# A change to a kernel

A Trainium2 kernel in raw Bass. Each change is traced through the code before it is run; then its result is given, and at the end why.

## The reference

~~~python
import numpy as np
import jax
import jax.numpy as jnp
def _softmax(x, axis=-1):
    return jax.nn.softmax(x, axis=axis)
def _gelu(x):
    return jax.nn.gelu(x, approximate=True)
def _silu(x):
    return jax.nn.silu(x)
def _sigmoid(x):
    return jax.nn.sigmoid(x)
def _layernorm(x, axis=-1, eps=1e-05):
    m = jnp.mean(x, axis=axis, keepdims=True)
    v = jnp.var(x, axis=axis, keepdims=True)
    return (x - m) / jnp.sqrt(v + eps)
def _scatter_add(tgt, idx, src, axis=0):
    return tgt.at[idx].add(src)
def _segment_sum(src, seg, n):
    return jax.ops.segment_sum(src, seg, n)
kernel_name = 'mk_rec_standalone_d1_rec_r8_d40e78'
def setup_inputs(seed: int=0):
    np.random.seed(seed)
    _w = jnp.asarray
    def _rec_inputs():
        import jax
        import jax.numpy as jnp
        _rk = jax.random.key(seed)
        r_inputs = -0.000612844 + 1.00049 * jax.random.normal(jax.random.fold_in(_rk, 1), (512, 50, 32), jnp.float32)
        return r_inputs
    r_inputs = _rec_inputs()
    def _L0_rec_setup():
        import jax, jax.numpy as jnp
        import numpy as np
        key = jax.random.key(seed)
        k1, k2 = jax.random.split(key)
        B, F, E = (256, 50, 32)
        inputs = jax.random.normal(k1, (B, F, E), dtype=jnp.float32)
        limit = np.sqrt(6.0 / (E + E)).astype(np.float32)
        bilinear_kernel = jax.random.uniform(k2, (F, E, E), dtype=jnp.float32, minval=-limit, maxval=limit)
        return {'inputs': inputs, 'bilinear_kernel': bilinear_kernel, 'field_size': F, 'embedding_size': E}
    _L0_rec_all = _L0_rec_setup()
    _L0_rec_in = {k: v for k, v in _L0_rec_all.items() if k in ('bilinear_kernel',)}
    del _L0_rec_all
    return {'r_inputs': r_inputs, 'L0_rec_bilinear_kernel': _L0_rec_in['bilinear_kernel']}
def reference(r_inputs, L0_rec_bilinear_kernel):
    import jax
    import jax.numpy as jnp
    def _L0_rec_ref(inputs, bilinear_kernel, field_size, embedding_size):
        import jax, jax.numpy as jnp
        import numpy as np
        x = jnp.reshape(inputs, (-1, field_size, embedding_size))
        proj = jnp.einsum('bfe,feg->bfg', x, bilinear_kernel)
        out = proj[:, :, None, :] * x[:, None, :, :]
        B = x.shape[0]
        return out.reshape(B, field_size * field_size, embedding_size)
    y = _L0_rec_ref(r_inputs, L0_rec_bilinear_kernel, 50, 32)
    return y
_drawn_inputs = setup_inputs
def setup_inputs(seed=0):
    import zlib
    import numpy as np
    out = dict(_drawn_inputs(seed))
    spreads = {}
    factors = {}
    for name, (base, spread) in spreads.items():
        noise = np.random.default_rng([zlib.crc32(name.encode()), seed]).standard_normal(out[name].shape)
        drawn = base * np.exp(spread * noise) if base else spread * noise
        out[name] = jnp.asarray(drawn.astype(out[name].dtype))
    for name, factor in factors.items():
        out[name] = (out[name] * factor).astype(out[name].dtype)
    return out
~~~

## The kernel

This version passes the check below.

~~~python
import concourse.bass as bass
from concourse import mybir
from contextlib import ExitStack
P = 128
RING = 27
GROUP = 4
LOTS = ([4] * 12 + [2]) * 4
FIRST_LOTS = 2
BANKS = 6
IN_FLIGHT = 8
CHUNKS = [2, 2, 2, 5, 7, 9] + [9] * 19 + [2]
LOTS_PER_TILE = 13
POOL_LOTS = [1, 4, 9, 22, 35]
TURN_LOTS = [7, 8, 10, 11]
def spans(counts):
    at = 0
    for n in counts:
        yield at, at + n
        at += n
def field_products_kernel(nc: bass.Bass, x: bass.AP, w: bass.AP, out: bass.AP):
    fp32 = mybir.dt.float32
    ALU = mybir.AluOpType
    B, F, E = x.shape
    TILES = B // P
    ROW = F * E
    FIELDS = TILES * F
    HEAD = ROW // 2
    FIRST = FIRST_LOTS * GROUP
    lots = list(spans(LOTS))
    chunks = list(spans(CHUNKS))
    assert TILES * P == B and lots[-1][1] == FIELDS and chunks[-1][1] == FIELDS
    assert all(a // RING == (b - 1) // RING for a, b in chunks)
    pool_fields = [f for n in POOL_LOTS for f in range(*lots[n])]
    cuts = sorted({a for a, _ in lots} | {a for a, _ in chunks} | set(range(0, FIELDS, F)) | {FIELDS})
    pieces = [(a, b) for a, b in zip(cuts, cuts[1:]) if a not in pool_fields]
    pieces_until = [sum(e <= b for _, e in pieces) for b in range(FIELDS + 1)]
    pool_until = [sum(f < b for f in pool_fields) for b in range(FIELDS + 1)]
    lot_of = [n for n, (a, b) in enumerate(lots) for _ in range(a, b)]
    chunk_of = [c for c, (a, b) in enumerate(chunks) for _ in range(a, b)]
    def times_stored(c):
        return 16 * (c // IN_FLIGHT + 1)
    x_rows = x.rearrange("(p t) f e -> p (t f e)", p=P)
    w_rows = w.rearrange("f e g -> e f g")
    out_rows = out.rearrange("(p t) q e -> p (t q e)", p=P)
    with ExitStack() as ctx:
        def sb(name, shape):
            return ctx.enter_context(nc.sbuf_tensor(name, shape, fp32, align_bytes=256))
        def ps(name, shape):
            return ctx.enter_context(nc.psum_tensor(name, shape, fp32))
        def sem(name):
            return ctx.enter_context(nc.semaphore(name))
        ring = sb("ring", [P, RING * ROW])
        x_sb = sb("x_sb", [P, TILES * ROW])
        w_sb = sb("w_sb", [P, ROW])
        turned = sb("turned", [P, LOTS_PER_TILE * P])
        w_first = turned[0:E, 0:FIRST * E]
        ident = turned[:, FIRST * E:FIRST * E + P]
        xT = turned[:, FIRST * E + P:FIRST * E + 3 * P]
        proj_sb = sb("proj_sb", [P, 2 * GROUP * E])
        xT_ps = ps("xT_ps", [P, 2 * 512])
        proj_ps = ps("proj_ps", [P, BANKS * 512])
        x_head_loaded = sem("x_head_loaded")
        x_tile_loaded = sem("x_tile_loaded")
        x_rest_loaded = sem("x_rest_loaded")
        w_first_loaded = sem("w_first_loaded")
        w_zero = sem("w_zero")
        w_first_zero = sem("w_first_zero")
        w_copied = sem("w_copied")
        w_loaded = sem("w_loaded")
        ident_zero = sem("ident_zero")
        ident_ready = sem("ident_ready")
        transposed = sem("transposed")
        x_turned = sem("x_turned")
        xT_ready = sem("xT_ready")
        projected = sem("projected")
        filled = sem("filled")
        proj_copied = sem("proj_copied")
        pool_filled = sem("pool_filled")
        stored = [sem(f"stored{s}") for s in range(IN_FLIGHT)]
        turned_lots = turned[:, :].rearrange("e (n b) -> e n b", b=P)
        w_fields = w_sb[:, :].rearrange("e (f g) -> e f g", g=E)
        w_first_fields = w_first.rearrange("e (f g) -> e f g", g=E)
        with nc.Block() as block:
            @block.sync
            def _(sp):
                sp.dma_start(x_sb[:, 0:HEAD], x_rows[:, 0:HEAD]).then_inc(x_head_loaded, 16)
                sp.dma_start(x_sb[:, HEAD:ROW], x_rows[:, HEAD:ROW]).then_inc(x_tile_loaded, 16)
                sp.dma_start(x_sb[:, ROW:TILES * ROW], x_rows[:, ROW:TILES * ROW]).then_inc(x_rest_loaded, 16)
                sp.wait_ge(w_zero, 2)
                for i in range(GROUP):
                    sp.dma_start(w_fields[i * E:(i + 1) * E, FIRST + i:F:GROUP, :],
                                  w_rows[:, FIRST + i:F:GROUP, :]).then_inc(w_loaded, 16)
                for c, (a, b) in enumerate(chunks):
                    if c >= IN_FLIGHT:
                        sp.wait_ge(stored[c % IN_FLIGHT], times_stored(c - IN_FLIGHT))
                    if pieces_until[b] > pieces_until[a]:
                        sp.wait_ge(filled, pieces_until[b])
                    if pool_until[b] > pool_until[a]:
                        sp.wait_ge(pool_filled, pool_until[b])
                    slot = a % RING
                    sp.dma_start(out_rows[:, a * ROW:b * ROW],
                                 ring[:, slot * ROW:(slot + b - a) * ROW]).then_inc(stored[c % IN_FLIGHT], 16)
                for c in range(len(chunks) - IN_FLIGHT, len(chunks)):
                    sp.wait_ge(stored[c % IN_FLIGHT], times_stored(c))
            @block.gpsimd
            def _(pool):
                nc.gpsimd.memset(w_sb[:, HEAD:ROW], 0.0).then_inc(w_zero, 1)
                nc.gpsimd.memset(ident, 0.0).then_inc(ident_zero, 1)
                pool.wait_ge(ident_zero, 1)
                nc.gpsimd.affine_select(out=ident, in_=ident, compare_op=ALU.not_equal, fill=1.0,
                                        base=0, pattern=[[-1, P]], channel_multiplier=1).then_inc(ident_ready, 1)
                pool.wait_ge(x_head_loaded, 16)
                pool.wait_ge(x_tile_loaded, 16)
                for k, f in enumerate(pool_fields):
                    if f == pool_fields[2 * GROUP]:
                        pool.wait_ge(x_rest_loaded, 16)
                    pool.wait_ge(proj_copied, k // GROUP + 1)
                    if f >= RING:
                        c = chunk_of[f - RING]
                        pool.wait_ge(stored[c % IN_FLIGHT], times_stored(c))
                    slot = f % RING
                    x_col = (f // F) * ROW
                    proj_col = k % (2 * GROUP) * E
                    nc.gpsimd.tensor_tensor(
                        out=ring[:, slot * ROW:(slot + 1) * ROW].rearrange("p (j e) -> p j e", e=E),
                        in0=x_sb[:, x_col:x_col + ROW].rearrange("p (j e) -> p j e", e=E),
                        in1=proj_sb[:, proj_col:proj_col + E].rearrange("p (a g) -> p a g", a=1)
                        .to_broadcast([P, F, E]),
                        op=ALU.mult).then_inc(pool_filled, 1)
            @block.vector
            def _(dve):
                nc.vector.memset(w_sb[:, 0:FIRST * E], 0.0).then_inc(w_first_zero, 1)
                nc.vector.memset(w_sb[:, FIRST * E:HEAD], 0.0).then_inc(w_zero, 1)
                dve.wait_ge(w_first_zero, 1)
                dve.wait_ge(w_first_loaded, 16)
                for i in range(GROUP):
                    nc.vector.tensor_copy(out=w_fields[i * E:(i + 1) * E, i:FIRST:GROUP, :],
                                          in_=w_first_fields[:, i:FIRST:GROUP, :]).then_inc(w_copied, 1)
                def turn(t, quarter):
                    rows = slice(quarter * E, (quarter + 1) * E)
                    x_fields = x_sb[rows, t * ROW:(t + 1) * ROW].rearrange("p (f e) -> p f e", e=E)
                    for i in range(GROUP):
                        n = len(range(i, F, GROUP))
                        nc.vector.transpose(out=turned_lots[i * E:(i + 1) * E, 0:n, rows],
                                            in_=x_fields[:, i:F:GROUP, :]).then_inc(x_turned, 1)
                dve.wait_ge(x_head_loaded, 16)
                dve.wait_ge(x_tile_loaded, 16)
                freed = 0
                for a, b in pieces:
                    if a == F:
                        dve.wait_ge(x_rest_loaded, 16)
                    while b > RING and freed <= chunk_of[b - 1 - RING]:
                        dve.wait_ge(stored[freed % IN_FLIGHT], times_stored(freed))
                        freed += 1
                    n = lot_of[a]
                    dve.wait_ge(projected, n + 1)
                    fields = b - a
                    slot = a % RING
                    x_col = (a // F) * ROW
                    proj_col = (n % BANKS) * 512 + (a - lots[n][0]) * E
                    nc.vector.tensor_tensor(
                        out=ring[:, slot * ROW:(slot + fields) * ROW].rearrange("p (i j e) -> p i j e", i=fields, e=E),
                        in0=x_sb[:, x_col:x_col + ROW].rearrange("p (a j e) -> p a j e", a=1, e=E)
                        .to_broadcast([P, fields, F, E]),
                        in1=proj_ps[:, proj_col:proj_col + fields * E].rearrange("p (i a g) -> p i a g", a=1, g=E)
                        .to_broadcast([P, fields, F, E]),
                        op=ALU.mult).then_inc(filled, 1)
                    t = a // F
                    if t + 1 < TILES and n % LOTS_PER_TILE in TURN_LOTS and b == lots[n][1]:
                        quarter = TURN_LOTS.index(n % LOTS_PER_TILE)
                        if quarter == 0:
                            if t == 0:
                                dve.wait_ge(x_rest_loaded, 16)
                            dve.wait_ge(projected, LOTS_PER_TILE * (t + 1))
                        turn(t + 1, quarter)
            @block.scalar
            def _(act):
                act.dma_start(w_first_fields, w_rows[:, 0:FIRST, :]).then_inc(w_first_loaded, 16)
                def copy_projection(k):
                    n = POOL_LOTS[k]
                    act.wait_ge(projected, n + 1)
                    if k >= 2:
                        act.wait_ge(pool_filled, (k - 1) * GROUP)
                    bank = (n % BANKS) * 512
                    col = (k % 2) * GROUP * E
                    nc.scalar.copy(proj_sb[:, col:col + GROUP * E],
                                   proj_ps[:, bank:bank + GROUP * E]).then_inc(proj_copied, 1)
                for n in range(LOTS_PER_TILE):
                    a, b = lots[n]
                    act.wait_ge(transposed, n + 1)
                    if n >= 2:
                        act.wait_ge(projected, n - 1)
                    if n >= BANKS and n - BANKS not in POOL_LOTS:
                        act.wait_ge(filled, pieces_until[lots[n - BANKS][1]])
                    rows = (b - a) * E
                    nc.scalar.copy(xT[0:rows, (n % 2) * P:(n % 2 + 1) * P],
                                   xT_ps[0:rows, (n % 2) * 512:(n % 2) * 512 + P]).then_inc(xT_ready, 1)
                    if n - 1 in POOL_LOTS:
                        copy_projection(POOL_LOTS.index(n - 1))
                for k, n in enumerate(POOL_LOTS):
                    if n > LOTS_PER_TILE:
                        copy_projection(k)
            @block.tensor
            def _(pe):
                def transpose(n):
                    a, b = lots[n]
                    half = (n % 2) * 512
                    if n >= 2:
                        pe.wait_ge(xT_ready, n - 1)
                    if a <= F // 2 < b:
                        pe.wait_ge(x_tile_loaded, 16)
                    nc.tensor.transpose(xT_ps[0:(b - a) * E, half:half + P], x_sb[:, a * E:b * E],
                                        ident).then_inc(transposed, 1)
                def project(n, source):
                    a, b = lots[n]
                    bank = (n % BANKS) * 512
                    rows = (b - a) * E
                    f = a % F
                    nc.tensor.matmul(proj_ps[:, bank:bank + rows], source, w_sb[0:rows, f * E:f * E + rows],
                                     start=True, stop=True).then_inc(projected, 1)
                pe.wait_ge(ident_ready, 1)
                pe.wait_ge(x_head_loaded, 16)
                transpose(0)
                for n in range(LOTS_PER_TILE):
                    if n + 1 < LOTS_PER_TILE:
                        transpose(n + 1)
                    if n == 0:
                        pe.wait_ge(w_copied, GROUP)
                    if n == FIRST_LOTS:
                        pe.wait_ge(w_loaded, 16 * GROUP)
                    pe.wait_ge(xT_ready, n + 1)
                    rows = (lots[n][1] - lots[n][0]) * E
                    project(n, xT[0:rows, (n % 2) * P:(n % 2 + 1) * P])
                for n in range(LOTS_PER_TILE, len(lots)):
                    t, i = divmod(n, LOTS_PER_TILE)
                    if i == 0:
                        pe.wait_ge(x_turned, 16 * t)
                    if n - BANKS in POOL_LOTS:
                        pe.wait_ge(proj_copied, POOL_LOTS.index(n - BANKS) + 1)
                    else:
                        pe.wait_ge(filled, pieces_until[lots[n - BANKS][1]])
                    rows = (lots[n][1] - lots[n][0]) * E
                    project(n, turned[0:rows, i * P:(i + 1) * P])
_INS = ['r_inputs', 'L0_rec_bilinear_kernel']
def kernel(**inputs):
    import numpy as _np
    import concourse.bacc as _bacc
    from concourse import mybir as _mybir
    from concourse.bass_utils import run_bass_kernel_spmd as _run
    nc = _bacc.Bacc("TRN2", target_bir_lowering=False, num_devices=1)
    arrays, args = {}, []
    for name in _INS:
        a = _np.ascontiguousarray(inputs[name])
        arrays[f"in_{name}_dram"] = a
        args.append(nc.dram_tensor(f"in_{name}_dram", a.shape, _mybir.dt.from_np(a.dtype), kind="ExternalInput").ap())
    b, f, e = inputs['r_inputs'].shape
    out = nc.dram_tensor("out_0_dram", (b, f * f, e), _mybir.dt.float32, kind="ExternalOutput").ap()
    field_products_kernel(nc, *args, out)
    r = _run(nc, [arrays], core_ids=[0])
    return r.results[0]["out_0_dram"]
~~~

## The check

Each version is built for the chip and then run in the instruction-level simulator with its race detector on. The run must end, and the outputs must be finite and agree with the reference within bounds. A version can fail by a data race, a semaphore race, a deadlock, NaN or inf, wrong values, a read of memory that it has not written, or a refusal by the build. The simulator fills memory that was never written with NaN and refuses most reads of bytes that still belong to an earlier tile. The race detector takes semaphore waits and drains, with what follows from them, as order. Queue order serves between TensorE's matmuls and transposes, except in the row-tile case below; on another engine it does not order a compute instruction's write after an earlier compute instruction's read, whatever the distance. It also counts as data races, when nothing orders them, two engines on one PSUM bank and 32-partition quadrant, reads included; two matmuls from different row tiles of one tiling mode into one bank and quadrant; and two Pool instructions in which different Q7 cores both read or both write the same 16 partitions, the cores being counted from each operand's start partition. A wait on an engine's compute instruction covers its earlier compute instructions. Most reads of SBUF or PSUM bytes last written under another tensor's name are refused, padding included.

## Change 1, to the kernel above

~~~diff
--- before.py
+++ after.py
@@ -6,12 +6,12 @@
 GROUP = 4
 LOTS = ([4] * 12 + [2]) * 4
 FIRST_LOTS = 2
-BANKS = 6
+SHARES = [[0], [1], [4, 9], [2, 3, 5, 6], [7, 8, 10, 11], [12]]
 IN_FLIGHT = 8
 CHUNKS = [2, 2, 2, 5, 7, 9] + [9] * 19 + [2]
 LOTS_PER_TILE = 13
-POOL_LOTS = [1, 4, 9, 22, 35]
-TURN_LOTS = [7, 8, 10, 11]
+POOL_LOTS = [1, 4, 9, 14, 27]
+TURN_LOTS = [7, 8, 10, 12]
 def spans(counts):
     at = 0
     for n in counts:
@@ -30,6 +30,13 @@
     chunks = list(spans(CHUNKS))
     assert TILES * P == B and lots[-1][1] == FIELDS and chunks[-1][1] == FIELDS
     assert all(a // RING == (b - 1) // RING for a, b in chunks)
+    bank_of = {i: bank for bank, share in enumerate(SHARES) for i in share}
+    def place(n):
+        i = n % LOTS_PER_TILE
+        return bank_of[i] * 512 + SHARES[bank_of[i]].index(i) * P
+    def bank_written(n):
+        i = n % LOTS_PER_TILE
+        return n - i + max(SHARES[bank_of[i]]) + 1
     pool_fields = [f for n in POOL_LOTS for f in range(*lots[n])]
     cuts = sorted({a for a, _ in lots} | {a for a, _ in chunks} | set(range(0, FIELDS, F)) | {FIELDS})
     pieces = [(a, b) for a, b in zip(cuts, cuts[1:]) if a not in pool_fields]
@@ -58,7 +65,7 @@
         xT = turned[:, FIRST * E + P:FIRST * E + 3 * P]
         proj_sb = sb("proj_sb", [P, 2 * GROUP * E])
         xT_ps = ps("xT_ps", [P, 2 * 512])
-        proj_ps = ps("proj_ps", [P, BANKS * 512])
+        proj_ps = ps("proj_ps", [P, len(SHARES) * 512])
         x_head_loaded = sem("x_head_loaded")
         x_tile_loaded = sem("x_tile_loaded")
         x_rest_loaded = sem("x_rest_loaded")
@@ -153,11 +160,11 @@
                         dve.wait_ge(stored[freed % IN_FLIGHT], times_stored(freed))
                         freed += 1
                     n = lot_of[a]
-                    dve.wait_ge(projected, n + 1)
+                    dve.wait_ge(projected, bank_written(n))
                     fields = b - a
                     slot = a % RING
                     x_col = (a // F) * ROW
-                    proj_col = (n % BANKS) * 512 + (a - lots[n][0]) * E
+                    proj_col = place(n) + (a - lots[n][0]) * E
                     nc.vector.tensor_tensor(
                         out=ring[:, slot * ROW:(slot + fields) * ROW].rearrange("p (i j e) -> p i j e", i=fields, e=E),
                         in0=x_sb[:, x_col:x_col + ROW].rearrange("p (a j e) -> p a j e", a=1, e=E)
@@ -172,33 +179,32 @@
                             if t == 0:
                                 dve.wait_ge(x_rest_loaded, 16)
                             dve.wait_ge(projected, LOTS_PER_TILE * (t + 1))
+                        if quarter == GROUP - 1:
+                            dve.wait_ge(proj_copied, sum(m < LOTS_PER_TILE * (t + 1) for m in POOL_LOTS))
                         turn(t + 1, quarter)
             @block.scalar
             def _(act):
                 act.dma_start(w_first_fields, w_rows[:, 0:FIRST, :]).then_inc(w_first_loaded, 16)
                 def copy_projection(k):
                     n = POOL_LOTS[k]
-                    act.wait_ge(projected, n + 1)
+                    act.wait_ge(projected, bank_written(n))
                     if k >= 2:
                         act.wait_ge(pool_filled, (k - 1) * GROUP)
-                    bank = (n % BANKS) * 512
                     col = (k % 2) * GROUP * E
                     nc.scalar.copy(proj_sb[:, col:col + GROUP * E],
-                                   proj_ps[:, bank:bank + GROUP * E]).then_inc(proj_copied, 1)
+                                   proj_ps[:, place(n):place(n) + GROUP * E]).then_inc(proj_copied, 1)
                 for n in range(LOTS_PER_TILE):
                     a, b = lots[n]
                     act.wait_ge(transposed, n + 1)
                     if n >= 2:
                         act.wait_ge(projected, n - 1)
-                    if n >= BANKS and n - BANKS not in POOL_LOTS:
-                        act.wait_ge(filled, pieces_until[lots[n - BANKS][1]])
                     rows = (b - a) * E
                     nc.scalar.copy(xT[0:rows, (n % 2) * P:(n % 2 + 1) * P],
                                    xT_ps[0:rows, (n % 2) * 512:(n % 2) * 512 + P]).then_inc(xT_ready, 1)
-                    if n - 1 in POOL_LOTS:
+                    if n - 1 in POOL_LOTS and bank_written(n - 1) <= n:
                         copy_projection(POOL_LOTS.index(n - 1))
                 for k, n in enumerate(POOL_LOTS):
-                    if n > LOTS_PER_TILE:
+                    if bank_written(n) > n + 1:
                         copy_projection(k)
             @block.tensor
             def _(pe):
@@ -213,10 +219,10 @@
                                         ident).then_inc(transposed, 1)
                 def project(n, source):
                     a, b = lots[n]
-                    bank = (n % BANKS) * 512
+                    col = place(n)
                     rows = (b - a) * E
                     f = a % F
-                    nc.tensor.matmul(proj_ps[:, bank:bank + rows], source, w_sb[0:rows, f * E:f * E + rows],
+                    nc.tensor.matmul(proj_ps[:, col:col + rows], source, w_sb[0:rows, f * E:f * E + rows],
                                      start=True, stop=True).then_inc(projected, 1)
                 pe.wait_ge(ident_ready, 1)
                 pe.wait_ge(x_head_loaded, 16)
@@ -231,16 +237,11 @@
                     pe.wait_ge(xT_ready, n + 1)
                     rows = (lots[n][1] - lots[n][0]) * E
                     project(n, xT[0:rows, (n % 2) * P:(n % 2 + 1) * P])
-                for n in range(LOTS_PER_TILE, len(lots)):
-                    t, i = divmod(n, LOTS_PER_TILE)
-                    if i == 0:
-                        pe.wait_ge(x_turned, 16 * t)
-                    if n - BANKS in POOL_LOTS:
-                        pe.wait_ge(proj_copied, POOL_LOTS.index(n - BANKS) + 1)
-                    else:
-                        pe.wait_ge(filled, pieces_until[lots[n - BANKS][1]])
-                    rows = (lots[n][1] - lots[n][0]) * E
-                    project(n, turned[0:rows, i * P:(i + 1) * P])
+                with pe.Fori(GROUP * GROUP, TILES * GROUP * GROUP, GROUP * GROUP) as turns:
+                    pe.wait_ge(x_turned, turns)
+                    for i in range(LOTS_PER_TILE):
+                        rows = (lots[i][1] - lots[i][0]) * E
+                        project(i, turned[0:rows, i * P:(i + 1) * P])
 _INS = ['r_inputs', 'L0_rec_bilinear_kernel']
 def kernel(**inputs):
     import numpy as _np
~~~

### Trace

1. The diff, hunk by hunk.
 - Constants: `BANKS` gives way to `SHARES`, `POOL_LOTS` becomes [1, 4, 9, 14, 27], and `TURN_LOTS` becomes [7, 8, 10, 12].
 - New helpers: `place(n)` gives a PSUM column, `bank_written(n)` a count of `projected`.
 - `proj_ps` stays at six banks.
 - DVE waits `bank_written(n)` and reads at `place(n)`. Before the last quarter turn it also waits on `proj_copied`.
 - ACT copies from `place(n)`. Its wait on `filled` is gone, and both conditions that call `copy_projection` change.
 - PE writes at `place(n)`. The unrolled later tiles become a `Fori` over 16, 32, 48, without the per-bank waits on `filled` and `proj_copied`.

2. Placement. Lots 0, 1 and 12 have banks 0, 1 and 5 alone. Lots 4 and 9 share bank 2 at columns 0 and 128. Lots 2, 3, 5, 6 fill bank 3, and lots 7, 8, 10, 11 fill bank 4. A full lot is 4 × 32 = 128 fp32, so four fill 512 columns exactly. Each matmul is a complete group; the Trainium skill's PSUM page says a first matmul clears bits over the bank, not data, so sharing loses no finished product. Lot 12 has 64 rows and a bank of its own.

3. Can a reader meet PE in a shared bank? For lots 2, 3, 5, 6 `bank_written` is 7; for 4 and 9 it is 10; for 7, 8, 10, 11 it is 12; for 12 it is 13. In tile 1, lot 15 gives 15 - 2 + 6 + 1 = 20. Each wait covers the last writer of the bank in that tile. `dve.wait_ge(projected, bank_written(n))` closes this direction for DVE, and `act.wait_ge(projected, bank_written(n))` for ACT's copies.

4. Can PE overwrite a bank still being read? In the `Fori`, PE waits `x_turned` at 16, 32, 48. Each tile's sixteen transposes end only after lot 12's piece of the previous tile, since `TURN_LOTS` ends at 12. A wait on DVE's instruction covers its earlier ones, so every DVE read of that tile is done. ACT's reads are meant to be covered by `dve.wait_ge(proj_copied, sum(m < LOTS_PER_TILE * (t + 1) for m in POOL_LOTS))`, with thresholds 3, 4, 5. The idea holds if ACT reaches those counts; that needs checking.
 The first turn, at lot 7, still waits `projected` ≥ 13, so overwriting `ident` and `xT` in `turned` stays ordered.
 The removed ACT wait on `filled` guarded bank reuse inside tile 0. No bank column is written twice there now, and shared banks are covered by step 3.

5. Which copies does ACT issue, and in what order? In the loop over n the condition is `n - 1 in POOL_LOTS and bank_written(n - 1) <= n`.
 - n = 2: lot 1, 2 <= 2, so k = 0 is copied to half 0.
 - n = 5: lot 4, 10 <= 5 is false, so nothing is copied.
 - n = 10: lot 9, 10 <= 10, so k = 2 is copied to half 0, after `pool_filled` ≥ 4.
 The tail then tests `bank_written(n) > n + 1`.
 - Lot 1: 2 > 2, no.
 - Lot 4: 10 > 5, yes, so k = 1 is copied to half 1.
 - Lot 9: 10 > 10, no.
 - Lot 14: `bank_written` is 14 - 1 + 1 + 1 = 15, and 15 > 15 is false.
 - Lot 27: 28 > 28 is false.
 The order on ACT is therefore k = 0, 2, 1, and k = 3 and 4 are never issued.

6. What does Pool make of that order? Pool's fields are 4–7, 16–19, 36–39, 54–57, 104–107. For field 16, k = 4, it waits `proj_copied` ≥ 2 and reads `proj_col` = 4 × 32 = 128, in half 1. The second increment comes from the copy of lot 9 into half 0. The only writer of half 1 is k = 1, the third copy. So no wait orders ACT's write of columns 128–255 before Pool's reads for k = 4 to 7.
 Does another semaphore order the pair? k = 1 waits only on `projected` ≥ 10, because the `k >= 2` clause skips it. Pool's other waits there are on the x loads. Nothing does. This is an unordered write and read of the same SBUF bytes.

7. Is the place reached? ACT at n = 10 waits `pool_filled` ≥ 4. Pool needs `proj_copied` ≥ 1, given at n = 2, and fields 4–7 lie below `RING`, so no store is awaited. Both sides advance. After the second increment Pool may start field 16 at once, while ACT still has the `xT` copies for n = 11 and 12 ahead of k = 1. Pool can thus read half 1 before its first write; with a different overlap the bytes arrive in time. The race holds on either schedule.

8. Does the run end? `proj_copied` stops at 3. Pool at k = 12, field 54, waits for 4. DVE, before the fourth quarter with t = 1, also waits for sum(m < 26) = 4. SP waits `pool_filled` for the chunk holding field 54. No printed line supplies the fourth increment, so the run would hang as well. This comes much later than step 7, in tile 1.

9. Other places. `project(i, ...)` in the `Fori` uses the same weight columns and `place(i)` per tile, as `f = a % F` gave before. `x_turned` reaches 16 per turned tile: four quarters of four. How `Fori` handles the register wait is not printed, so nothing is concluded from it.

10. Weighing. Two faults come from the same pair of conditions. The copies of lots 4 and 9 are swapped against Pool's counting, so ACT's write of `proj_sb` half 1 and Pool's read of it are unordered on every schedule, in tile 0. The missing copies for lots 14 and 27 stop Pool and DVE for ever, later. An unwritten read is a timing-dependent face of the first fault. The forecast is failure, most likely reported as the data race on `proj_sb`, with the unwritten read and the hang as the alternatives.

Verdict before the run: it fails with a data race (chance of passing: 2 in 100).

### Result

The version failed with a data race.

~~~text
RaceCondition: Single-core race (core 0)
READ(proj_sb) without proper synchronization with prior op WRITE(proj_sb) which is Activation instruction #17, but this READ is only synchronized with Activation instructions through #14.
Prior Instruction I-468 : ACT TensorCopy wait:S[projected]>=10 out=[dt.float32@proj_sb_set+128:[[256, 128], [1, 128]]] in=[dt.float32@proj_ps_set+1024:[[3072, 128], [1, 128]]]  update:S[proj_copied]++1
Current Instruction I-163 :  PL TensorTensor wait:S[proj_copied]>=2 out=[dt.float32@ring_set+25600:[[43200, 128], [1, 1600]]] in=[dt.float32@x_sb_set:[[6400, 128], [1, 1600]], dt.float32@proj_sb_set+128:[[256, 128], [0, 50], [1, 32]]] op=AluOpType.mult  update:S[pool_filled]++1
~~~

## Trying a fix

Steps 5 and 6 found it: I-468 is the copy of lot 4 waiting `projected` >= 10, and I-163 is Pool's field 16 waiting `proj_copied` >= 2. Selecting lots by `bank_written` restores k = 1 before k = 2 and also issues step 8's missing copies.

~~~diff
--- before.py
+++ after.py
@@ -202,8 +202,9 @@
                     nc.scalar.copy(xT[0:rows, (n % 2) * P:(n % 2 + 1) * P],
                                    xT_ps[0:rows, (n % 2) * 512:(n % 2) * 512 + P]).then_inc(xT_ready, 1)
-                    if n - 1 in POOL_LOTS and bank_written(n - 1) <= n:
-                        copy_projection(POOL_LOTS.index(n - 1))
+                    for k, m in enumerate(POOL_LOTS):
+                        if bank_written(m) == n:
+                            copy_projection(k)
                 for k, n in enumerate(POOL_LOTS):
-                    if bank_written(n) > n + 1:
+                    if bank_written(n) >= LOTS_PER_TILE:
                         copy_projection(k)
             @block.tensor
~~~

The counts 2, 10, 10, 15, 28 give k = 0 at n = 2, k = 1 and 2 at n = 10, and k = 3 and 4 in the tail, so `proj_copied` reaches 5 in Pool's order. The wait for `pool_filled` >= 4 at n = 10 needs only lot 1. The remaining risk is a second fault in the `Fori` or in the shared banks, though the transposes order PE's rewrites after both readers. Chance of passing: 88 in 100.

The patched version passed the check.

The pass bears out the copy order and the five increments in the simulator; the patched version was not run on a chip. The patch cures the fault and keeps the shared banks and the `Fori`; the check reported no fault at any other place.

## Why change 1 failed

Where a wait counts fewer than all the copies that may have been made by then, the count says which of them are done only if they are issued in the order counted. Pool's wait for 2 is of that kind; DVE's wait for 3 in tile 0 takes in all three copies and holds in either order. Before the change, `if n - 1 in POOL_LOTS` issued k = 0, 1, 2 in the loop and `if n > LOTS_PER_TILE` issued k = 3, 4 after it, each once and in Pool's order.

The fault could bite on a chip too: the Trainium skill's "Trainium Architecture — The Big Picture" page says engines run in parallel and synchronize only through semaphores, so Pool could multiply by unwritten or late bytes (not run).

The trace in hindsight. Steps 5 and 6 decided it, and the message confirms them. Step 8's second fault, the copies of lots 14 and 27 that are never issued, was not met in the failing run. The patched version lacks it: its tail takes both lots, since 15 and 28 are at least 13, so five copies are issued, enough for the waits of 4 and 5. Its pass also settles step 9's left-out point, how `pe.Fori` feeds the wait on `x_turned`, for the simulator only.

To carry over. When a change alters the conditions or the order in which counted copies are issued, list the order in which each one is issued and match every waiting count to the copy whose bytes are then read; also check that every copy is issued once.
